# A change to a kernel

A Trainium2 kernel in Tile for eight cores. Each change is traced through the code before it is run; then its result is given, and at the end why.

## The inputs

From the reference program:

~~~python
kernel_name = 'mk_adaln_ffn_d1_seqx_r8_f92179'
_drawn_inputs = setup_float32
def setup_float32(seed: int=0):
    np.random.seed(seed)
    _w = jnp.asarray
    def _rec_inputs():
        import jax
        import jax.numpy as jnp
        _rk = jax.random.key(0)
        x = 7.22e-05 + 1 * jax.random.normal(jax.random.fold_in(_rk, 1), (16, 128, 256), jnp.float32)
        _lenS = 128 - jax.random.randint(jax.random.fold_in(_rk, 7), (16,), 0, max(1, 128 // 4) + 1, jnp.int32)
        _lenS2 = 128 - jax.random.randint(jax.random.fold_in(_rk, 8), (16,), 0, max(1, 128 // 4) + 1, jnp.int32)
        cond_2048 = jax.random.bernoulli(jax.random.fold_in(_rk, 11), 0.5063, (16, 256)).astype(jnp.float32)
        return (x, cond_2048)
    x, cond_2048 = _rec_inputs()
    def _L0_cond_setup():
        import jax, jax.numpy as jnp
        import numpy as np
        NH = 8
        NEG = -1e+30
        key = jax.random.key(0)
        k1, k2, k3, k4 = jax.random.split(key, 4)
        B, D, T = (4, 128, 256)
        x = jax.random.normal(k1, (B, D, T), dtype=jnp.float32)
        mask = jax.random.randint(k2, (B, T), 0, 2).astype(jnp.float32)
        lim = float(np.sqrt(6.0 / (D + D)))
        Wq = jax.random.uniform(k3, (D, D), dtype=jnp.float32, minval=-lim, maxval=lim)
        Wo = jax.random.uniform(k4, (D, D), dtype=jnp.float32, minval=-lim, maxval=lim)
        return {'x': x, 'mask': mask, 'Wq': Wq, 'Wo': Wo}
    _L0_cond_all = _L0_cond_setup()
    _L0_cond_in = {k: v for k, v in _L0_cond_all.items() if k in ('Wq', 'Wo')}
    del _L0_cond_all
    def _L0_ffn_setup():
        import jax, jax.numpy as jnp
        import numpy as np
        B, S, H, I, E = (2, 256, 256, 176, 8)
        TOP_K = 2
        key = jax.random.key(0)
        k0, k1, k2, k3, k4 = jax.random.split(key, 5)
        scale = float(np.sqrt(2.0 / (H + I)))
        return {'hidden_states': jax.random.normal(k0, (B, S, H), dtype=jnp.float32), 'router_w': jax.random.normal(k1, (E, H), dtype=jnp.float32) * H ** (-0.5), 'gate_w': jax.random.normal(k2, (E, I, H), dtype=jnp.float32) * scale, 'up_w': jax.random.normal(k3, (E, I, H), dtype=jnp.float32) * scale, 'down_w': jax.random.normal(k4, (E, H, I), dtype=jnp.float32) * scale}
    _L0_ffn_all = _L0_ffn_setup()
    _L0_ffn_in = {k: v for k, v in _L0_ffn_all.items() if k in ('router_w', 'gate_w', 'up_w', 'down_w')}
    del _L0_ffn_all
    return {'x': x, 'cond_2048': cond_2048, 'L0_cond_Wq': _L0_cond_in['Wq'], 'L0_cond_Wo': _L0_cond_in['Wo'], 'L0_ffn_router_w': _L0_ffn_in['router_w'], 'L0_ffn_gate_w': _L0_ffn_in['gate_w'], 'L0_ffn_up_w': _L0_ffn_in['up_w'], 'L0_ffn_down_w': _L0_ffn_in['down_w']}
def setup_float32(seed=0):
    import zlib
    import numpy as np
    out = dict(_drawn_inputs(seed))
    spreads = {}
    factors = {}
    for name, (base, spread) in spreads.items():
        noise = np.random.default_rng([zlib.crc32(name.encode()), seed]).standard_normal(out[name].shape)
        drawn = base * np.exp(spread * noise) if base else spread * noise
        out[name] = jnp.asarray(drawn.astype(out[name].dtype))
    for name, factor in factors.items():
        out[name] = (out[name] * factor).astype(out[name].dtype)
    return out
def setup_inputs():
    return {k: jnp.asarray(v).astype(jnp.bfloat16) for k, v in setup_float32(0).items()}
~~~

## The kernel

This version passes the check below.

~~~python
import numpy as np
import concourse.bass as bass
from concourse import mybir
from concourse.masks import make_identity
from concourse.replica_groups import get_cc_xor_peer_info
F32, BF16, U32 = mybir.dt.float32, mybir.dt.bfloat16, mybir.dt.uint32
ACTF = mybir.ActivationFunctionType
ALU = mybir.AluOpType
ET = mybir.EngineType
NEG = 1.0e30
E, I, H, NH, DK = 8, 176, 256, 8, 16
NJ = E * I // 128
def input_shard_spec():
    c = ("core_a", "core_b", "hbm")
    return {"x": (c, None, None), "cond_2048": (c, None)}
def consts():
    sel = np.zeros((E, E * I), np.float32)
    for e in range(E):
        sel[e, e * I:(e + 1) * I] = NEG
    return sel
def kernel(tc, ins, outs):
    nc = tc.nc
    import ml_dtypes
    x, mask = ins["x"], ins["cond_2048"]
    out = outs[0]
    cdram = nc.inline_tensor(consts().astype(ml_dtypes.bfloat16), name="kconst")
    with tc.tile_pool(name="sb", bufs=1) as sb, \
         tc.tile_pool(name="wk", bufs=4) as wk, \
         tc.tile_pool(name="pt", bufs=4) as ptp, \
         tc.tile_pool(name="ps", bufs=1, space=bass.MemoryType.PSUM) as ps, \
         nc.allow_low_precision("bf16 operands"), \
         tc.manual_schedule(engines={ET.PE, ET.Activation, ET.DVE, ET.SP, ET.Pool}):
        xs = sb.tile([128, 2, 256], BF16, name="xs")
        mbc = sb.tile([128, 2, 256], BF16, name="mbc")
        wq = sb.tile([128, 128], BF16, name="wq")
        wo = sb.tile([128, 128], BF16, name="wo")
        rw = sb.tile([E, 256], BF16, name="rw")
        sel = sb.tile([128, E * I], BF16, name="sel")
        gT = sb.tile([128, 2, E * I], BF16, name="gT")
        uT = sb.tile([128, 2, E * I], BF16, name="uT")
        wdr = sb.tile([128, E, 2, I], BF16, name="wdr")
        wd = sb.tile([128, 2, E, I], BF16, name="wd")
        dT = sb.tile([128, NJ, 256], BF16, name="dT")
        ident = sb.tile([128, 128], BF16, name="ident")
        nc.sync.dma_start(out=wq[:], in_=ins["L0_cond_Wq"][:, :])
        nc.scalar.dma_start(out=xs[:, 0, :], in_=x[0, :, :])
        nc.sync.dma_start(out=mbc[:], in_=mask[:, :].partition_broadcast(128))
        nc.sync.dma_start(out=xs[:, 1, :], in_=x[1, :, :])
        nc.sync.dma_start(out=wo[:], in_=ins["L0_cond_Wo"][:, :])
        make_identity(nc, ident[:])
        nc.gpsimd.dma_start(out=rw[:], in_=ins["L0_ffn_router_w"][:, :])
        nc.gpsimd.dma_start(out=wdr[:], in_=ins["L0_ffn_down_w"][:, :, :].rearrange("e (p a) i -> p e a i", a=2))
        nc.gpsimd.memset(sel[:], 0.0)
        nc.gpsimd.dma_start(out=sel[0:E, :], in_=cdram[:, :])
        for lo, hi in ((0, 768), (768, E * I)):
            for W, n in ((gT, "gate"), (uT, "up")):
                nc.sync.dma_start_transpose(out=W[:, :, lo:hi], in_=ins[f"L0_ffn_{n}_w"][:, :, :].rearrange("e i h -> (e i) h")[lo:hi])
        zz = sb.tile([128, 128], BF16, name="zz")
        wqp = sb.tile([128, NH, 32], BF16, name="wqp")
        c128 = sb.tile([128, NH], BF16, name="c128")
        onesb = sb.tile([128, NH], BF16, name="onesb")
        nc.vector.memset(zz[:], 0.0)
        nc.vector.memset(wqp[:], 0.0)
        nc.vector.memset(c128[:], 1.0 / 128)
        nc.vector.memset(onesb[:], 1.0)
        iota = sb.tile([128, E], F32, name="iota")
        nc.gpsimd.iota(iota[:], [[1, E]], base=0, channel_multiplier=0, allow_small_or_imprecise_dtypes=True)
        oh = [sb.tile([128, 128], BF16, name=f"oh{b}") for b in range(2)]
        for b in range(2):
            nc.gpsimd.memset(oh[b][:], 0.0)
        for a in range(2):
            nc.gpsimd.tensor_copy(wd[:, a], wdr[:, :, a, :])
        for a in range(2):
            nc.sync.dma_start_transpose(out=dT[:, :, a * 128:(a + 1) * 128], in_=wd[:, a, :, :].rearrange("p e i -> p (e i)"))
        def bank(k, dt=F32, banks=1):
            n = banks * (512 if dt == F32 else 1024)
            return ps.tile([128, n], dt, name=f"bk{k}_{n}", offset=2048 * k)
        warm = bank(5)
        def warmup(n):
            for _ in range(n):
                nc.tensor.matmul(warm[:, 0:128], lhsT=zz[:], rhs=zz[:], start=True, stop=True, skip_group_check=True)
        T = lambda name, shp, dt=BF16: [sb.tile(shp, dt, name=f"{name}{b}") for b in range(2)]
        xm, nm, nxm, XT, rm = (T(n, s) for n, s in (("xm", [128, 256]), ("nm", [128, 256]), ("nxm", [128, 256]), ("XT", [128, 2, 128]), ("rm", [128, 128])))
        VM, ndl, cx, cT, y = (T(n, s) for n, s in (("VM", [128, 2, NH, 17]), ("ndl", [128, NH]), ("cx", [128, 2, NH, 16]), ("cT", [128, 256]), ("y", [128, 256])))
        wfac = T("wfac", [128, 1], F32)
        qT = [T(f"qT{b}", [128, 256]) for b in range(2)]
        woT = sb.tile([128, 128], BF16, name="woT")
        rT = sb.tile([128, 2, E], BF16, name="rT")
        hgw = lambda g: wqp[:, g * 4:(g + 1) * 4, :].rearrange("p h d -> p (h d)")
        pqs, pvs, pcs, Ps = {}, {}, {}, {}
        def qmm(b, g):
            pqs[b, g] = bank({(0, 0): 7, (0, 1): 4, (1, 0): 7, (1, 1): 6}[b, g])
            nc.tensor.matmul(pqs[b, g][:, 0:256], lhsT=hgw(g), rhs=xs[:, b, :], start=True, stop=True)
        def qcp(b, g):
            nc.vector.tensor_tensor(out=qT[b][g][:], in0=pqs[b, g][:, 0:256], in1=mbc[:, b, :], op=ALU.mult)
        def xmul(b):
            nc.vector.tensor_tensor(out=xm[b][:], in0=xs[:, b, :], in1=mbc[:, b, :], op=ALU.mult)
        def vmm(b):
            pv = bank(6 + b)[:, 0:272].rearrange("p (k h c) -> p k h c", k=2, c=17)
            for k in range(2):
                ks = slice(k * 128, (k + 1) * 128)
                nc.tensor.matmul(pv[:, k, :, 0:16], lhsT=xm[b][:, ks], rhs=wqp[:, :, 0:16], start=True, stop=True, skip_group_check=True)
                nc.tensor.matmul(pv[:, k, :, 16], lhsT=mbc[:, b, ks], rhs=c128[:], start=True, stop=True, skip_group_check=True)
            pvs[b] = pv
        def vcp(b):
            nc.vector.tensor_copy(VM[b][:], pvs[b])
        def uniform(b):
            junk = wk.tile([128, 256], BF16, name="junk")
            nx = wk.tile([128, 1], F32, name="nx")
            nd = wk.tile([128, 1], F32, name="nd")
            nc.vector.scalar_tensor_tensor(out=junk[:], in0=mbc[:, b, :], scalar=1.0, in1=xs[:, b, :], op0=ALU.subtract, op1=ALU.mult, accum_out=nx[:])
            nc.vector.tensor_scalar(out=nm[b][:], in0=mbc[:, b, :], scalar1=1.0, scalar2=None, op0=ALU.subtract, op1=ALU.add, accum_out=nd[:])
            nc.vector.tensor_scalar(out=nxm[b][:], in0=nm[b][:], scalar1=nx[:, 0:1], scalar2=None, op0=ALU.mult)
            nc.vector.tensor_scalar(out=ndl[b][:], in0=onesb[:], scalar1=nd[:, 0:1], scalar2=1.0 / 128, op0=ALU.mult, op1=ALU.mult)
        def smm(b, h2):
            g, hl = h2 // 2, (h2 % 2) * 2
            pS = bank(2 * (h2 % 2), banks=2)
            for k in range(2):
                for d in range(2):
                    r = 32 * (hl + d)
                    nc.tensor.matmul(pS[:, d * 512 + k * 256:d * 512 + (k + 1) * 256], lhsT=qT[b][g][r:r + 32, k * 128:(k + 1) * 128],
                                     rhs=qT[b][g][r:r + 32, :], start=True, stop=True)
            Ps[b, h2] = pS
        def ex(b, h2, split=False):
            P = ptp.tile([128, 2, 2, 256], BF16, name="P")
            s = Ps[b, h2][:].rearrange("p (d k q) -> p d k q", d=2, k=2)
            if split:
                for k in range(2):
                    nc.scalar.activation(P[:, :, k, :], s[:, :, k, :], ACTF.Exp, scale=0.25)
            else:
                nc.scalar.activation(P[:], s, ACTF.Exp, scale=0.25)
            Ps[b, h2] = P
        def ctx(b, h2):
            if h2 == 0:
                pcs[b] = bank(4)[:].rearrange("p (a f) -> p a f", a=2)[:, :, 0:136].rearrange("p a (h c) -> p a h c", c=17)
            for d in range(2):
                h = h2 * 2 + d
                for qt in range(2):
                    for k in range(2):
                        nc.tensor.matmul(pcs[b][:, qt, h, :], lhsT=Ps[b, h2][:, d, k, qt * 128:(qt + 1) * 128], rhs=VM[b][:, k, h, :],
                                         start=(h == 0 and qt == 0 and k == 0), stop=False, skip_group_check=True)
        def init(b):
            for qt in range(2):
                qs = slice(qt * 128, (qt + 1) * 128)
                nc.tensor.matmul(pcs[b][:, qt, :, 0:16], lhsT=nxm[b][:, qs], rhs=wqp[:, :, 0:16], start=False, stop=False, skip_group_check=True)
                nc.tensor.matmul(pcs[b][:, qt, :, 16], lhsT=nm[b][:, qs], rhs=ndl[b][:], start=False, stop=False, skip_group_check=True)
        def norm(b):
            rc = wk.tile([128, 2, NH, 1], F32, name="rc")
            nc.vector.reciprocal(rc[:], pcs[b][:, :, :, 16:17])
            nc.vector.tensor_tensor(out=cx[b][:], in0=pcs[b][:, :, :, 0:16], in1=rc[:].to_broadcast([128, 2, NH, 16]), op=ALU.mult)
        pr, v8s = {}, {}
        M = T("M", [128, E])
        def rproj(b):
            pm = bank(2 if b else 6)[:, 0:8]
            for qt in range(2):
                nc.tensor.matmul(pm, lhsT=cx[b][:, qt].rearrange("p h c -> p (h c)"), rhs=rT[:, qt, :], start=(qt == 0), stop=(qt == 1))
            nc.vector.tensor_copy(M[b][:], pm)
        def ctrans(b):
            pT = bank(3 if b else 7, BF16)
            for qt in range(2):
                nc.tensor.transpose(pT[:, qt * 128:(qt + 1) * 128], cx[b][:, qt].rearrange("p h c -> p (h c)"), ident[:])
            nc.vector.tensor_copy(cT[b][:], pT[:, 0:256])
        def rlog(b):
            pr[b] = bank(4 if b else 5)[:, 0:8]
            nc.tensor.matmul(pr[b], lhsT=woT[:], rhs=M[b][:], start=True, stop=True)
            v8 = v8s[b] = wk.tile([128, 8], F32, name="v8")
            nc.vector.max(out=v8[:], in_=pr[b])
        def rarg(b):
            i8 = wk.tile([128, 8], U32, name="i8")
            nc.vector.max_index(out=i8[:], in_max=v8s[b][:], in_values=pr[b])
            nc.vector.tensor_scalar(out=oh[b][:, 0:E], in0=iota[:], scalar1=i8[:, 0:1], scalar2=1.0, op0=ALU.is_equal, op1=ALU.subtract)
        def oproj(b):
            pXb = bank(2 if b else 6)[:, 0:256]
            for tt in range(2):
                nc.tensor.matmul(pXb[:, tt * 128:(tt + 1) * 128], lhsT=cT[b][:, tt * 128:(tt + 1) * 128], rhs=woT[:], start=True, stop=True, skip_group_check=True)
            nc.vector.tensor_copy(XT[b][:].rearrange("p a e -> p (a e)"), pXb)
        def rmask(b):
            pO = bank(4 if b else 5, BF16)
            nc.tensor.transpose(pO[:, 0:128], oh[b][:], ident[:])
            nc.vector.tensor_copy(rm[b][:], pO[:, 0:128])
        def weight(b):
            dz = wk.tile([128, 1], F32, name="dz")
            nc.vector.tensor_tensor(out=dz[:], in0=v8s[b][:, 0:1], in1=v8s[b][:, 1:2], op=ALU.subtract)
            th = wk.tile([128, 1], F32, name="th")
            nc.scalar.activation(th[:], dz[:], ACTF.Tanh, scale=0.5)
            nc.vector.tensor_scalar(out=wfac[b][:], in0=th[:], scalar1=1.0, scalar2=0.5, op0=ALU.add, op1=ALU.mult)
        CH = [list(range(j, min(j + 2, NJ))) for j in range(0, NJ, 2)]
        gus, acts, pys = {}, {}, {}
        def gu(b, c):
            t = bank(((7, 6, 0, 1, 7, 6), (3, 2, 0, 1, 7, 6))[b][c])[:]
            g = gus[b, c] = t.rearrange("p (n s t) -> p n s t", s=2, t=128)
            for d, j in enumerate(CH[c]):
                sl = slice(j * 128, (j + 1) * 128)
                for tt in range(2):
                    for s, W in ((0, gT), (1, uT)):
                        nc.tensor.matmul(g[:, d, s, :], lhsT=W[:, tt, sl], rhs=XT[b][:, tt, :],
                                         start=(d == 0 and tt == 0 and s == 0), stop=(s == 1 and tt == 1), skip_group_check=True)
        def msk(b, c):
            for d, j in enumerate(CH[c]):
                nc.tensor.matmul(gus[b, c][:, d, 0, :], lhsT=sel[:, j * 128:(j + 1) * 128], rhs=rm[b][:], start=False, stop=True, skip_group_check=True)
        def act(b, c):
            n, g = len(CH[c]), gus[b, c]
            t = wk.tile([128, 2, 128], F32, name="t")
            nc.scalar.activation(t[:, 0:n], g[:, 0:n, 0, :], ACTF.Silu)
            a = acts[b, c] = wk.tile([128, 2, 128], BF16, name="a")
            nc.vector.tensor_tensor(out=a[:, 0:n], in0=t[:, 0:n], in1=g[:, 0:n, 1, :], op=ALU.mult)
        def down(b, c):
            if c == 0:
                pys[b] = bank(4 if b else 5)
            for d, j in enumerate(CH[c]):
                nc.tensor.matmul(pys[b][:, 0:256], lhsT=acts[b, c][:, d, :], rhs=dT[:, j, :], start=(j == 0), stop=(j == NJ - 1))
        def fin(b):
            yv, pv, xv = (t.rearrange(s, a=2) for t, s in ((y[b][:], "p (q a) -> p a q"), (pys[b][:, 0:256], "p (a q) -> p a q"), (xs[:, b, :], "p (q a) -> p a q")))
            for lo in (0, 64):
                s = slice(lo, lo + 64)
                nc.vector.scalar_tensor_tensor(out=yv[:, :, s], in0=pv[:, :, s], scalar=wfac[b][:, 0:1], in1=xv[:, :, s], op0=ALU.mult, op1=ALU.add)
        warmup(18)
        pw = bank(6, BF16)
        nc.tensor.transpose(pw[:, 0:128], wq[:], ident[:])
        nc.vector.tensor_copy(wqp[:, :, 0:16], pw[:, 0:128].rearrange("p (h d) -> p h d", h=NH))
        warmup(5)
        qmm(0, 0)
        qmm(0, 1)
        warmup(4)
        qcp(0, 0)
        xmul(0)
        smm(0, 0)
        ex(0, 0, True)
        qcp(0, 1)
        vmm(0)
        smm(0, 1)
        ex(0, 1)
        vcp(0)
        xmul(1)
        qmm(1, 0)
        qcp(1, 0)
        warmup(2)
        smm(0, 2)
        ex(0, 2)
        qmm(1, 1)
        uniform(0)
        qcp(1, 1)
        ctx(0, 0)
        warmup(3)
        smm(0, 3)
        ex(0, 3)
        vmm(1)
        vcp(1)
        ctx(0, 1)
        init(0)
        pw = bank(6, BF16)
        nc.tensor.transpose(pw[:, 0:128], wo[:], ident[:])
        for tt in range(2):
            nc.tensor.transpose(pw[:, 128 + tt * 8:136 + tt * 8], rw[:, tt * 128:(tt + 1) * 128], ident[0:E, 0:E])
        nc.vector.tensor_copy(woT[:], pw[:, 0:128])
        nc.vector.tensor_copy(rT[:], pw[:, 128:144].rearrange("p (g e) -> p g e", g=2))
        uniform(1)
        smm(1, 0)
        ex(1, 0)
        ctx(0, 2)
        warmup(6)
        ctx(0, 3)
        norm(0)
        smm(1, 1)
        ex(1, 1)
        warmup(4)
        smm(1, 2)
        ex(1, 2)
        rproj(0)
        ctrans(0)
        ctx(1, 0)
        init(1)
        rlog(0)
        oproj(0)
        rarg(0)
        smm(1, 3)
        ex(1, 3)
        ctx(1, 1)
        gu(0, 0)
        rmask(0)
        ctx(1, 2)
        gu(0, 1)
        ctx(1, 3)
        norm(1)
        msk(0, 0)
        act(0, 0)
        msk(0, 1)
        gu(0, 2)
        msk(0, 2)
        rproj(1)
        ctrans(1)
        act(0, 1)
        gu(0, 3)
        rlog(1)
        oproj(1)
        rarg(1)
        act(0, 2)
        msk(0, 3)
        down(0, 0)
        gu(0, 4)
        rmask(1)
        act(0, 3)
        msk(0, 4)
        down(0, 1)
        gu(0, 5)
        msk(0, 5)
        act(0, 4)
        down(0, 2)
        gu(1, 0)
        msk(1, 0)
        act(0, 5)
        down(0, 3)
        gu(1, 1)
        msk(1, 1)
        down(0, 4)
        weight(0)
        act(1, 0)
        gu(1, 2)
        msk(1, 2)
        down(0, 5)
        act(1, 1)
        fin(0)
        gu(1, 3)
        msk(1, 3)
        down(1, 0)
        weight(1)
        act(1, 2)
        gu(1, 4)
        msk(1, 4)
        down(1, 1)
        act(1, 3)
        gu(1, 5)
        msk(1, 5)
        down(1, 2)
        act(1, 4)
        down(1, 3)
        act(1, 5)
        down(1, 4)
        down(1, 5)
        fin(1)
        recv = [sb.tile([128, 8, 256], BF16, name=f"recv{b}") for b in range(2)]
        ov = out[:, :, :].rearrange("(r b) p t -> b p r t", r=8)
        GR = ((1, 6), (6, 8))
        with tc.collective(replica_groups=[list(range(8))], shared_outs=[recv[0][:], recv[1][:]], sems=4) as cc:
            for b in range(2):
                for arm in tc.SwitchCoreId([ET.Pool, ET.SP], n=128):
                    r = arm.logical % 8
                    if r:
                        info = get_cc_xor_peer_info(arm.logical, r, node_id_4=arm.node_id_4)
                        slot = cc.sems[2 * b + (r >= GR[1][0])]
                        for hs in (slice(0, 128), slice(128, 256)):
                            cc.remote_dma(recv[b][:, r, hs], y[b][:, hs], remote_sem=slot, pid=info.peer_pid, routing_id=info.peer_routing_id,
                                          dma_engine_mask=info.peer_dma_mask)
                    else:
                        cnt = [2 * sum(bin(get_cc_xor_peer_info(arm.logical + q, q, node_id_4=arm.node_id_4).peer_dma_mask).count("1") for q in range(*g)) for g in GR]
                        if b == 0:
                            cc.wait_entry_barrier(synchronizes=[recv[0][:], recv[1][:]])
                        nc.sync.dma_start(out=ov[b, :, 0], in_=y[b][:])
                        for g in range(2):
                            rs = slice(*GR[g])
                            cc.wait_inc(cc.sems[2 * b + g], cnt[g], acquire=[recv[b][:, rs]])
                            nc.sync.dma_start(out=ov[b, :, rs], in_=recv[b][:, rs])
~~~

## The check

Each version is built for the chip and then run in the instruction-level simulator with its race detector on. The run must end, and the outputs must be finite and agree with the reference within bounds. A version can fail by a data race, a semaphore race, a deadlock, NaN or inf, wrong values, a read of memory that it has not written, or a refusal by the build. The simulator fills memory that was never written with NaN and refuses most reads of bytes that still belong to an earlier tile. Tile gives a tile its slot at its first write; tiles of one tag take their slots in the order in which the code first writes them, while other ready work may be reordered; a deadlock over slots is found when the kernel is built.

## Change 1, to the kernel above

~~~diff
--- before.py
+++ after.py
@@ -1,4 +1,3 @@
-import numpy as np
 import concourse.bass as bass
 from concourse import mybir
 from concourse.masks import make_identity
@@ -7,23 +6,15 @@
 ACTF = mybir.ActivationFunctionType
 ALU = mybir.AluOpType
 ET = mybir.EngineType
-NEG = 1.0e30
 E, I, H, NH, DK = 8, 176, 256, 8, 16
 NJ = E * I // 128
 def input_shard_spec():
     c = ("core_a", "core_b", "hbm")
     return {"x": (c, None, None), "cond_2048": (c, None)}
-def consts():
-    sel = np.zeros((E, E * I), np.float32)
-    for e in range(E):
-        sel[e, e * I:(e + 1) * I] = NEG
-    return sel
 def kernel(tc, ins, outs):
     nc = tc.nc
-    import ml_dtypes
     x, mask = ins["x"], ins["cond_2048"]
     out = outs[0]
-    cdram = nc.inline_tensor(consts().astype(ml_dtypes.bfloat16), name="kconst")
     with tc.tile_pool(name="sb", bufs=1) as sb, \
          tc.tile_pool(name="wk", bufs=4) as wk, \
          tc.tile_pool(name="pt", bufs=4) as ptp, \
@@ -35,11 +26,10 @@
         wq = sb.tile([128, 128], BF16, name="wq")
         wo = sb.tile([128, 128], BF16, name="wo")
         rw = sb.tile([E, 256], BF16, name="rw")
-        sel = sb.tile([128, E * I], BF16, name="sel")
         gT = sb.tile([128, 2, E * I], BF16, name="gT")
         uT = sb.tile([128, 2, E * I], BF16, name="uT")
         wdr = sb.tile([128, E, 2, I], BF16, name="wdr")
-        wd = sb.tile([128, 2, E, I], BF16, name="wd")
+        wd = sb.tile([128, 2, NJ, E, 16], BF16, name="wd")
         dT = sb.tile([128, NJ, 256], BF16, name="dT")
         ident = sb.tile([128, 128], BF16, name="ident")
         nc.sync.dma_start(out=wq[:], in_=ins["L0_cond_Wq"][:, :])
@@ -49,12 +39,13 @@
         nc.sync.dma_start(out=wo[:], in_=ins["L0_cond_Wo"][:, :])
         make_identity(nc, ident[:])
         nc.gpsimd.dma_start(out=rw[:], in_=ins["L0_ffn_router_w"][:, :])
+        iota = sb.tile([128, E], F32, name="iota")
+        nc.gpsimd.iota(iota[:], [[1, E]], base=0, channel_multiplier=0, allow_small_or_imprecise_dtypes=True)
+        hold = sb.tile([128, 512], F32, name="hold")
+        nc.gpsimd.memset(hold[:], 0.0)
         nc.gpsimd.dma_start(out=wdr[:], in_=ins["L0_ffn_down_w"][:, :, :].rearrange("e (p a) i -> p e a i", a=2))
-        nc.gpsimd.memset(sel[:], 0.0)
-        nc.gpsimd.dma_start(out=sel[0:E, :], in_=cdram[:, :])
-        for lo, hi in ((0, 768), (768, E * I)):
-            for W, n in ((gT, "gate"), (uT, "up")):
-                nc.sync.dma_start_transpose(out=W[:, :, lo:hi], in_=ins[f"L0_ffn_{n}_w"][:, :, :].rearrange("e i h -> (e i) h")[lo:hi])
+        for W, n in ((gT, "gate"), (uT, "up")):
+            nc.sync.dma_start_transpose(out=W[:], in_=ins[f"L0_ffn_{n}_w"][:, :, :].rearrange("e i h -> (e i) h"))
         zz = sb.tile([128, 128], BF16, name="zz")
         wqp = sb.tile([128, NH, 32], BF16, name="wqp")
         c128 = sb.tile([128, NH], BF16, name="c128")
@@ -63,15 +54,11 @@
         nc.vector.memset(wqp[:], 0.0)
         nc.vector.memset(c128[:], 1.0 / 128)
         nc.vector.memset(onesb[:], 1.0)
-        iota = sb.tile([128, E], F32, name="iota")
-        nc.gpsimd.iota(iota[:], [[1, E]], base=0, channel_multiplier=0, allow_small_or_imprecise_dtypes=True)
-        oh = [sb.tile([128, 128], BF16, name=f"oh{b}") for b in range(2)]
-        for b in range(2):
-            nc.gpsimd.memset(oh[b][:], 0.0)
+        oh = [sb.tile([128, E], BF16, name=f"oh{b}") for b in range(2)]
         for a in range(2):
-            nc.gpsimd.tensor_copy(wd[:, a], wdr[:, :, a, :])
+            nc.gpsimd.tensor_copy(wd[:, a].rearrange("p j e i -> p e j i"), wdr[:, :, a, :].rearrange("p e (j i) -> p e j i", i=16))
         for a in range(2):
-            nc.sync.dma_start_transpose(out=dT[:, :, a * 128:(a + 1) * 128], in_=wd[:, a, :, :].rearrange("p e i -> p (e i)"))
+            nc.sync.dma_start_transpose(out=dT[:, :, a * 128:(a + 1) * 128], in_=wd[:, a].rearrange("p j e i -> p (j e i)"))
         def bank(k, dt=F32, banks=1):
             n = banks * (512 if dt == F32 else 1024)
             return ps.tile([128, n], dt, name=f"bk{k}_{n}", offset=2048 * k)
@@ -168,7 +155,7 @@
         def rarg(b):
             i8 = wk.tile([128, 8], U32, name="i8")
             nc.vector.max_index(out=i8[:], in_max=v8s[b][:], in_values=pr[b])
-            nc.vector.tensor_scalar(out=oh[b][:, 0:E], in0=iota[:], scalar1=i8[:, 0:1], scalar2=1.0, op0=ALU.is_equal, op1=ALU.subtract)
+            nc.vector.tensor_scalar(out=oh[b][:], in0=iota[:], scalar1=i8[:, 0:1], scalar2=None, op0=ALU.is_equal)
         def oproj(b):
             pXb = bank(2 if b else 6)[:, 0:256]
             for tt in range(2):
@@ -176,7 +163,7 @@
             nc.vector.tensor_copy(XT[b][:].rearrange("p a e -> p (a e)"), pXb)
         def rmask(b):
             pO = bank(4 if b else 5, BF16)
-            nc.tensor.transpose(pO[:, 0:128], oh[b][:], ident[:])
+            nc.tensor.transpose(pO[:, 0:128], oh[b][:].rearrange("p (e o) -> p e o", o=1).to_broadcast([128, E, 16]), ident[:])
             nc.vector.tensor_copy(rm[b][:], pO[:, 0:128])
         def weight(b):
             dz = wk.tile([128, 1], F32, name="dz")
@@ -190,20 +177,18 @@
             t = bank(((7, 6, 0, 1, 7, 6), (3, 2, 0, 1, 7, 6))[b][c])[:]
             g = gus[b, c] = t.rearrange("p (n s t) -> p n s t", s=2, t=128)
             for d, j in enumerate(CH[c]):
-                sl = slice(j * 128, (j + 1) * 128)
                 for tt in range(2):
                     for s, W in ((0, gT), (1, uT)):
-                        nc.tensor.matmul(g[:, d, s, :], lhsT=W[:, tt, sl], rhs=XT[b][:, tt, :],
+                        nc.tensor.matmul(g[:, d, s, :], lhsT=W[:, tt].rearrange("p (e i) -> p e i", e=E)[:, :, j * 16:(j + 1) * 16], rhs=XT[b][:, tt, :],
                                          start=(d == 0 and tt == 0 and s == 0), stop=(s == 1 and tt == 1), skip_group_check=True)
-        def msk(b, c):
-            for d, j in enumerate(CH[c]):
-                nc.tensor.matmul(gus[b, c][:, d, 0, :], lhsT=sel[:, j * 128:(j + 1) * 128], rhs=rm[b][:], start=False, stop=True, skip_group_check=True)
         def act(b, c):
             n, g = len(CH[c]), gus[b, c]
-            t = wk.tile([128, 2, 128], F32, name="t")
+            t = wk.tile([128, 2, 128], BF16, name="t")
             nc.scalar.activation(t[:, 0:n], g[:, 0:n, 0, :], ACTF.Silu)
+            um = wk.tile([128, 2, 128], BF16, name="um")
+            nc.vector.tensor_tensor(out=um[:, 0:n], in0=g[:, 0:n, 1, :], in1=rm[b][:].rearrange("p (o t) -> p o t", o=1).to_broadcast([128, n, 128]), op=ALU.mult)
             a = acts[b, c] = wk.tile([128, 2, 128], BF16, name="a")
-            nc.vector.tensor_tensor(out=a[:, 0:n], in0=t[:, 0:n], in1=g[:, 0:n, 1, :], op=ALU.mult)
+            nc.vector.tensor_tensor(out=a[:, 0:n], in0=t[:, 0:n], in1=um[:, 0:n], op=ALU.mult)
         def down(b, c):
             if c == 0:
                 pys[b] = bank(4 if b else 5)
@@ -282,11 +267,8 @@
         gu(0, 1)
         ctx(1, 3)
         norm(1)
-        msk(0, 0)
         act(0, 0)
-        msk(0, 1)
         gu(0, 2)
-        msk(0, 2)
         rproj(1)
         ctrans(1)
         act(0, 1)
@@ -295,42 +277,33 @@
         oproj(1)
         rarg(1)
         act(0, 2)
-        msk(0, 3)
         down(0, 0)
         gu(0, 4)
         rmask(1)
         act(0, 3)
-        msk(0, 4)
         down(0, 1)
         gu(0, 5)
-        msk(0, 5)
         act(0, 4)
         down(0, 2)
         gu(1, 0)
-        msk(1, 0)
         act(0, 5)
         down(0, 3)
         gu(1, 1)
-        msk(1, 1)
         down(0, 4)
         weight(0)
         act(1, 0)
         gu(1, 2)
-        msk(1, 2)
         down(0, 5)
         act(1, 1)
         fin(0)
         gu(1, 3)
-        msk(1, 3)
         down(1, 0)
         weight(1)
         act(1, 2)
         gu(1, 4)
-        msk(1, 4)
         down(1, 1)
         act(1, 3)
         gu(1, 5)
-        msk(1, 5)
         down(1, 2)
         act(1, 4)
         down(1, 3)
~~~

### Trace

1. The hunks, in order.
 - `numpy`, `NEG`, `consts` and `cdram` go.
 - `sel` goes; `wd` becomes `[128, 2, NJ, E, 16]`.
 - `iota` moves up; a new tile `hold` is memset on Pool before the `wdr` DMA.
 - The four half transposes become one each for `gT` and `uT`.
 - `oh` shrinks to `[128, E]`, and its memsets go.
 - The two `wd` copies and the `dT` transposes take the new order.
 - `rarg` writes 1/0; `rmask` transposes a broadcast of `oh`.
 - `gu` takes a strided `lhsT`; `msk` and its twelve calls go.
 - `act` gains tag `um`, `t` becomes BF16, and `rm` is read on VectorE.

2. Removed names. Does anything still use `np`, `NEG`, `sel` or `cdram`? `np` and `NEG` occurred only in `consts`, `sel` in its load and in `msk`, and `cdram` in the same load. Every `msk(` call in the sequence is deleted, from `msk(0, 0)` to `msk(1, 5)`. No dangling name remains.

3. Row ordering. I = 176 = 11·16 and NJ = 1408/128 = 11, so a chunk j now holds for each expert e the rows 16j..16j+15.
 - For j = 0, `W[:, tt].rearrange("p (e i) -> p e i", e=E)[:, :, 0:16]` picks columns 0–15, 176–191, ..., 1232–1247, which are 128 columns, with partition e·16+i of the output.
 - For j = 5 it picks 80–95 in each expert; for j = 10 it picks 160–175, the last 16, in bounds.
 - `wd[p, a, j, e, i]` receives `wdr[p, e, a, 16j+i]`. Its flattening `p (j e i)` puts block j at columns 128j, with e·16+i inside. After the transpose, `dT[:, j, :]` has the same partition order as `acts`. The contraction in `down` therefore matches, for j = 0, 5 and 10 alike.

4. Is every byte of `wd` written before the transposes read it? For each a, the copy covers 8·11·16 = 1408 elements, all of `wd[:, a]`. The operand has three free dimensions, with output steps 16, 128, 1; the input is `[128, 8, 11, 16]` too. Pool reads and writes SBUF only, and partitions come from dim 0. Tile records the dependency from the copy to the SP transpose. This closes.

5. The larger transposes. `in_` is `[1408, 256]` and `out=W[:]` is `[128, 2, 1408]`, the union of the earlier 768 and 640 rows. 1408 is 88·16, the dtype is two bytes, and the destination is SBUF. The Trainium skill's DMA page warns about transposes in flight on two streams; all four of these are on `nc.sync`, so there is one stream.

6. `oh` and `rmask`. Are the 128 columns of the transpose input all written? `oh[b]` is `[128, 8]`, and `tensor_scalar` with `op0=ALU.is_equal` and `scalar2=None` writes all 8. The view `[128, 8, 1]` broadcast to `[128, 8, 16]` repeats each value 16 times with step 0. Reads may repeat. The output is `pO[:, 0:128]`, 128 partitions in order (e, 16), columns = tokens. So `rm[e·16+i, t]` is 1 where the argmax of token t is e, matching the partition order of step 3. The output of the transpose is bf16 with unit step and even length, so the word pairing is aligned.

7. Operand legality on TensorE. A stationary operand with two free dimensions (steps 176 and 1), and one with step 0, are new. The moving operand `wqp[:, :, 0:16]` already has such a form, but that is another operand. The encoding of start plus step/count pairs gives room for later dimensions, which are element steps in the partition. The shape rule of the builder for this stationary form is not among the printed lines; a residual risk stays here.

8. Accumulation in `gu`. `start` is true only at d = 0, tt = 0, s = 0, which clears the bits of the bank. The other three regions overwrite first and add at tt = 1. Removing `msk` leaves the s = 0 regions with no `stop=True`. Is that fatal? `last_mm` has no hardware effect, and `pcs` likewise is read by `norm` with every matmul at `stop=False`, with `skip_group_check=True` on both. The regions hold the plain gate and up sums.

9. `act`, the ordering of reads. Before, VectorE's only read of g took `t` as input, so it followed ScalarE's Silu. Now `um` reads `g[:, 0:n, 1, :]` and `rm`, with no data edge from `t`. Can ScalarE and VectorE read bank 7 together in `act(0, 0)`? Read with read in the same bank and quadrant is a collision according to the Trainium skill's PSUM page. Both views come from one tile `t = bank(...)`, though, and Tile's bank-level tracking serializes any same-bank pair of two engines within a tensor. So Silu, earlier in the code, precedes `um`. The collision is closed by that edge, not by data flow.

10. Other aspects of `act`. `um` has one PSUM input and one SBUF input, which VectorE allows; the next multiply has two SBUF inputs, both at partition 0. For n = 1 (c = 5, CH = [10]) the broadcast is `[128, 1, 128]`. `rmask(0)` precedes `act(0, 0)` and `rmask(1)` precedes `act(1, 0)`, so `rm` is written first. Tags `um`, `t` and `a` have four slots; `um` and `t` are consumed inside the same call. At most three `a` tiles wait before `down(0, 0)`, and each later `act` has a matching `down`, so slots recur.

11. Bank reuse. `gu(0, 4)` takes bank 7 after `act(0, 0)`; `gu(0, 5)` takes 6 after `act(0, 1)`. `gu(1, 0)` takes 3 after `ctrans(1)`'s copy. `rmask(1)` uses bank 4, before `down(1, 0)` opens it; `rmask(0)` uses 5 before `down(0, 0)`. All reads of the old contents stand earlier in the code, so waits can be derived without a cycle.

12. Values. Silu(gate)·up·(1 or 0) equals the former result, where the unselected gate was driven to −1e30 and its Silu to zero. All factors are finite. `t` and `um` add bf16 roundings, a fraction of a percent per term, on a path whose `a` was already bf16.

13. Pool and space. `hold` is 2 KiB, written and never read; `um` adds 2 KiB, while `sel` frees 2.75 KiB and `t` halves. There is no growth that matters. The memset only delays the `wdr` DMA.

14. Weighing. Layouts, masks and dependencies agree. The riskiest new access is the read of g by `um` beside ScalarE's Silu in one bank, closed by the tracking over the single tile from `t = bank(...)`. A smaller doubt is the builder's acceptance of the strided and step-0 stationary operands. The forecast is a pass.

Verdict before the run: it passes the check (chance of passing: 80 in 100).

### Result

The version was refused by the build.

~~~text
AssertionError: matmul: the stationary operand (lhsT) lowers to [[2816, 128], [176, 8], [1, 16]], which must be a [K, M] pattern with exactly one free dimension (got 3 dims including the partition dim); slice or rearrange lhsT so its free dims merge (the compiler back end: "RHS AP can only have one free dimension")
~~~

## Trying a fix

The message refuses the `lhsT` in `gu`. Its 2816 is the partition step of `gT`, 2·1408 elements; `[176, 8]` and `[1, 16]` are the experts and the 16 adjacent rows. As 16·1 is not 176, they cannot merge into the single free dimension required. The rewritten `lhsT` line set it off. `rmask` repeats the slip: the data of a transpose is its stationary operand, here 8 columns by a step of 0. A repair must supply one free dimension while partition m still belongs to expert m//16. As 176 = 16·11, columns 11m+j do so with one step of 11, without copies of `gT` and `uT`. `wd` must then take row 11i+j of each expert, and `oh` must hold its 16 repeats as real columns, written by `rarg`.

~~~diff
--- before.py
+++ after.py
@@ -55,7 +55,7 @@
         nc.vector.memset(c128[:], 1.0 / 128)
         nc.vector.memset(onesb[:], 1.0)
-        oh = [sb.tile([128, E], BF16, name=f"oh{b}") for b in range(2)]
+        oh = [sb.tile([128, 128], BF16, name=f"oh{b}") for b in range(2)]
         for a in range(2):
-            nc.gpsimd.tensor_copy(wd[:, a].rearrange("p j e i -> p e j i"), wdr[:, :, a, :].rearrange("p e (j i) -> p e j i", i=16))
+            nc.gpsimd.tensor_copy(wd[:, a].rearrange("p j e i -> p e j i"), wdr[:, :, a, :].rearrange("p e (i j) -> p e j i", i=16))
         for a in range(2):
             nc.sync.dma_start_transpose(out=dT[:, :, a * 128:(a + 1) * 128], in_=wd[:, a].rearrange("p j e i -> p (j e i)"))
@@ -156,5 +156,5 @@
             i8 = wk.tile([128, 8], U32, name="i8")
             nc.vector.max_index(out=i8[:], in_max=v8s[b][:], in_values=pr[b])
-            nc.vector.tensor_scalar(out=oh[b][:], in0=iota[:], scalar1=i8[:, 0:1], scalar2=None, op0=ALU.is_equal)
+            nc.vector.tensor_scalar(out=oh[b][:].rearrange("p (e o) -> p e o", e=E), in0=iota[:].rearrange("p (e o) -> p e o", o=1).to_broadcast([128, E, 16]), scalar1=i8[:, 0:1], scalar2=None, op0=ALU.is_equal)
         def oproj(b):
             pXb = bank(2 if b else 6)[:, 0:256]
@@ -164,5 +164,5 @@
         def rmask(b):
             pO = bank(4 if b else 5, BF16)
-            nc.tensor.transpose(pO[:, 0:128], oh[b][:].rearrange("p (e o) -> p e o", o=1).to_broadcast([128, E, 16]), ident[:])
+            nc.tensor.transpose(pO[:, 0:128], oh[b][:], ident[:])
             nc.vector.tensor_copy(rm[b][:], pO[:, 0:128])
         def weight(b):
@@ -180,5 +180,5 @@
                 for tt in range(2):
                     for s, W in ((0, gT), (1, uT)):
-                        nc.tensor.matmul(g[:, d, s, :], lhsT=W[:, tt].rearrange("p (e i) -> p e i", e=E)[:, :, j * 16:(j + 1) * 16], rhs=XT[b][:, tt, :],
+                        nc.tensor.matmul(g[:, d, s, :], lhsT=W[:, tt].rearrange("p (m j) -> p j m", j=NJ)[:, j, :], rhs=XT[b][:, tt, :],
                                          start=(d == 0 and tt == 0 and s == 0), stop=(s == 1 and tt == 1), skip_group_check=True)
         def act(b, c):
~~~

Each `lhsT` in `gu` becomes 128 columns at step 11, ending at column 1407 for j = 10, and the transpose reads a plain `[128, 128]` tile. Partition e·16+i is row 11i+j of expert e in `acts` and `dT` alike, so `down` still contracts matching rows. Each of the two `oh` tiles grows by 240 bytes per partition. The refusal may have hidden a fault in `act`, whose broadcast of `rm` had not been built yet; a pass is likely. Chance of passing: 88 in 100.

The patched version passed the check.

The run confirms that the patched version builds and keeps its values; it was not run on a chip. The patch cures the fault for the check: new operands, no added order. It gives up chunks of adjacent rows and the shrinking of `oh`, whose zero memsets stay gone. That the builder would also have refused the old `rmask` input is not proven, as no run tested that hunk alone. `act` needed no repair.

## Why change 1 failed

The rule is the builder's, stated in its message: the free dimensions of `lhsT` must merge into one. Before the change, `gu` sliced 128 adjacent columns and `rmask` transposed a whole `[128, 128]` tile, so each was one run of step 1. By `out = in.T @ identity` in the Trainium skill's TensorE page, a transpose's input is likely under the same rule. `gu(0, 0)` is issued before `rmask(0)`, so only the former could show.

On a chip. The build refuses this version, so no program exists and nothing reaches a chip.

The trace in hindsight. Step 7 reached the place and did not close it: "A stationary operand with two free dimensions (steps 176 and 1), and one with step 0, are new." It argued from start plus step/count pairs that "later dimensions" have room, and set the rest down as residual risk. That encoding shows what an address pattern can express, not what the builder takes as `lhsT`.

The printed code hinted the other way. Every stationary operand of the passing kernel has one free dimension: `hgw` flattens with `p h d -> p (h d)`, and `rproj` and `ctrans` flatten `cx` with `p h c -> p (h c)`. As a matmul operand, the unmerged `wqp[:, :, 0:16]` occurs only as `rhs`.

Step 6 has the same gap: "Reads may repeat" says nothing of the dimension count of a transpose input. Step 14 called this "a smaller doubt" and ranked the closed bank question above it. The pass of the patched version bears out the bank, slot and `act` steps, which it left as they were.

To carry over. When a change slices, reorders or broadcasts a matmul's `lhsT`, write out its step/count pairs and check that the free dimensions merge into one, and check a transpose's input likewise, since the same rule likely holds there; a multi-dimensional `rhs` elsewhere in the kernel is no evidence for it.
